# A change to a kernel

A Trainium2 kernel in Tile. Each change is traced through the code before it is run; then its result is given, and at the end why.

## The kernel

This version passes the check below. Parts that the changes do not touch are left out, as marked.

~~~python
from contextlib import ExitStack
from itertools import chain
from types import SimpleNamespace
import concourse.bass as bass
import concourse.tile as tile
from concourse import mybir
from concourse.bass_utils import run_bass_kernel_spmd
from concourse.masks import make_identity, make_upper_triangular
from concourse._compat import with_exitstack
F32 = mybir.dt.float32
BF16 = mybir.dt.bfloat16
I32 = mybir.dt.int32
# ... lines 13 to 15 left out
PSUM = bass.MemoryType.PSUM
DRAM = bass.MemoryType.DRAM
P = 128
S = 256
NH = 16
D = 8
E = 8
NX = E + 1
FF = 512
NFC = FF // P
PT = 512
TT = PT // P
NK = 124
QB = 64
NQB = S // QB
# ... lines 31 to 36 left out
def bc(ap, axis, n):
    ap = ap.unsqueeze(axis)
    shape = list(ap.shape)
    shape[axis] = n
    return ap.to_broadcast(shape)
@with_exitstack
def model_kernel(ctx: ExitStack, tc: tile.TileContext, a: dict, out: bass.AP):
    nc = tc.nc
    B = a["x"].shape[0]
    T = B * S
    NT = T // P
    NP = T // PT
    NEARLY = NP // 2
    CAP = 2 * ((T + E - 1) // E)
# ... lines 51 to 54 left out
    const = ctx.enter_context(tc.tile_pool(name="const", bufs=1))
    dram = ctx.enter_context(tc.tile_pool(name="scratch", bufs=1, space=DRAM))
    NB = 2 * T // TB + E
    disp0 = dram.tile([NB * TB, P], F32, name="disp0")
    moe0 = dram.tile([NB * TB, P], F32, name="moe0")
    part = dram.tile([NP, P, 2, TT, P], F32, name="part")
    x1 = dram.tile([NP, P, TT, P], F32, name="x1")
    disp = dram.tile([E * CAP, P], F32, name="disp")
    moe = dram.tile([E * CAP, P], F32, name="moe")
    ident = const.tile([P, P], F32, name="ident")
    make_identity(nc, ident)
    identb = const.tile([P, P], BF16, name="identb")
    nc.vector.tensor_copy(identb, ident)
# ... lines 68 to 70 left out
    nc.gpsimd.iota(riota, [[-1, E]], base=E, channel_multiplier=0,
                   allow_small_or_imprecise_dtypes=True)
    hmask = const.tile([P, 4], F32, name="hmask")
    nc.sync.dma_start(hmask, a["hmask"])
    xn = const.tile([P, NT, P], F32, name="xn")
    logit = const.tile([P, NT, E], F32, name="logit")
    tri = const.tile([P, P], F32, name="tri")
    make_upper_triangular(nc, tri, val=1.0, diag=True)
# ... lines 79 to 91 left out
    def layernorm(pool, src, dst, n):
# ... lines 93 to 101 left out
        for i in range(n):
            nc.vector.tensor_scalar(dst[:, i, :], src[:, i, :], mv[:, i, 0:1], rs[:, i : i + 1],
                                    ALU.subtract, ALU.mult)
    def top2(pool, lg, n):
        ri = bc(riota, 1, n)
        found = []
        cur = lg
        for k in range(2):
# ... lines 110 to 112 left out
            nc.vector.tensor_tensor(eq, cur, bc(m, 2, E), ALU.is_equal)
            nc.vector.tensor_tensor(eq, eq, ri, ALU.mult)
# ... lines 115 to 117 left out
            nc.vector.tensor_tensor(oh, ri, bc(r, 2, E), ALU.is_equal)
            found.append((m, r, oh))
            if k == 0:
                rest = pool.tile([P, n, E], F32, tag="tkrest", name="tkrest")
                nc.vector.scalar_tensor_tensor(rest, oh, -OFF, lg, ALU.mult, ALU.add)
                cur = rest
        return found
    def counted(rp, pool, tag, oh0, oh1):
        NK2 = 2 * NT
        ohs = rp.tile([P, E, 2, NT], F32, name=f"{tag}ohs")
        for k, oh in enumerate((oh0, oh1)):
            nc.vector.tensor_copy(ohs[:, :, k, :], oh.rearrange("p n e -> p e n"))
        ohf = ohs.rearrange("p e k n -> p e (k n)")
        pst = pool(f"{tag}tot")
        for e in range(E):
            nc.tensor.matmul(pst[:NK2, e : e + 1], lhsT=ohf[:, e, :], rhs=ones[:, 0:1],
                             start=True, stop=True)
        tot = rp.tile([P, E], F32, name=f"{tag}tot")
        nc.vector.tensor_copy(tot[:NK2], pst[:NK2, :E])
        totb = rp.tile([P, E, P], F32, name=f"{tag}totb")
        nc.vector.tensor_copy(totb[:NK2], bc(tot[:NK2], 2, P))
        pos = []
        for i in range(2):
            ps = pool(f"{tag}pos").rearrange("p (e n) -> p e n", n=P)
            for e in range(4):
                o = ps[:, e, :NK2]
                nc.tensor.matmul(o, lhsT=tri, rhs=ohf[:, 4 * i + e, :], start=True, stop=False)
                nc.tensor.matmul(o, lhsT=totb[:NK2, 4 * i + e, :], rhs=stri[:NK2, :NK2],
                                 start=False, stop=True)
            pos.append(ps)
        return ohf, tot, pos
# ... lines 149 to 168 stand in the diff
        nc.scalar.dma_start(gw, a["gate_w"])
        nc.scalar.dma_start(gb, a["bias"].partition_broadcast(P))
        xs = []
        def load(p):
            x = wk.tile([P, TT, P], F32, tag="x", name="x", bufs=4)
            nc.sync.dma_start(x, xin[:, p * TT : (p + 1) * TT, :])
# ... lines 175 to 180 stand in the diff
        nc.scalar.dma_start(upb, a["sb_up"])
        nc.scalar.dma_start(dnb, a["sb_down"].partition_broadcast(P))
        nc.vector.tensor_scalar(dnb, dnb, 0.1, None, ALU.mult)
        vzs = []
        for n in range(2):
            vz = w0.tile([P, 2, NH, 32], F32, name=f"vz{n}")
            nc.gpsimd.memset(vz, 0.0)
            vzs.append(vz)
        zero = w0.tile([P, 256], F32, name="zero")
        nc.gpsimd.memset(zero, 0.0)
        def clear(rows):
            n, step = rows.shape[0], 256
            for i in range(0, n, step):
                m = min(step, n - i)
                nc.sync.dma_start(rows[i : i + m, :].rearrange("(p s) d -> p (s d)", p=P),
                                  zero[:, : m // P * P])
        def mm_tile(name):
            return ps_m.tile([P, 512], F32, tag="mm", name=name)
        def begin(p, x):
            t = slice(p * TT, (p + 1) * TT)
            layernorm(wk, x, xn[:, t, :], TT)
# ... lines 202 to 212 stand in the diff
        for p in range(NP):
            if p + 2 < NP:
                x.append(load(p + 2))
            if p == 1:
                clear(disp0)
            begin(p, x[p])
        nc.sync.dma_start(wqkvo, a["wqkvo"])
        nc.sync.dma_start(keymask, a["keymask"])
        nc.sync.dma_start(ob, a["o_b"].partition_broadcast(P))
        us = w0.tile([P, 1], F32, name="us")
        nc.sync.dma_start(us, a["unity"].partition_broadcast(P))
        nc.scalar.activation(us, us, AF.Sigmoid)
        nc.vector.tensor_scalar(us, us, D ** -0.5, None, ALU.mult)
        nc.vector.tensor_scalar(qscale, hmask, us, None, ALU.mult)
        with ExitStack() as cr:
            rp = cr.enter_context(tc.tile_pool(name="rp0", bufs=1))
            (_, _, oh0), (_, _, oh1) = top2(rp, logit, NT)
            ohf, tot, pos = counted(rp, mm_tile, "g", oh0, oh1)
            psn = mm_tile("psn")
            nc.tensor.matmul(psn[:, :E], lhsT=ones[: 2 * NT, :], rhs=tot[: 2 * NT], start=True, stop=True)
            NJ = T // TB
            starts = rp.tile([P, NJ], F32, name="starts")
            nc.gpsimd.iota(starts, [[TB, NJ]], base=0, channel_multiplier=0,
                           allow_small_or_imprecise_dtypes=True)
            more = rp.tile([P, E, NJ], F32, name="more")
            nc.vector.tensor_tensor(more, bc(psn[:, :E], 2, NJ), bc(starts, 1, E), ALU.is_gt)
            nb = rp.tile([P, E], F32, name="nb")
            nc.vector.tensor_reduce(nb, more, AX.X, ALU.add)
            ends = nb
            for d in (1, 2, 4):
                e2 = rp.tile([P, E], F32, name=f"ends{d}")
                nc.vector.tensor_copy(e2[:, :d], ends[:, :d])
                nc.vector.tensor_tensor(e2[:, d:], ends[:, d:], ends[:, : E - d], ALU.add)
                ends = e2
            base = rp.tile([P, E], F32, name="base")
            nc.vector.tensor_tensor(base, ends, nb, ALU.subtract)
            nc.vector.tensor_scalar(base, base, float(TB), -1.0, ALU.mult, ALU.add)
            own = rp.tile([P, E, 2 * NT], F32, name="own")
            for e in range(E):
                nc.vector.scalar_tensor_tensor(own[:, e, :], pos[e // 4][:, e % 4, : 2 * NT],
                                               base[:, e : e + 1], ohf[:, e, :], ALU.add, ALU.mult)
            slot = rp.tile([P, 2 * NT], F32, name="slot")
            nc.vector.tensor_reduce(slot, own.rearrange("p e n -> p n e"), AX.X, ALU.add)
            nc.vector.tensor_copy(slot0.rearrange("p k n -> p (k n)"), slot)
            blk = rp.tile([P, NB], F32, name="blk")
            nc.gpsimd.iota(blk, [[1, NB]], base=0, channel_multiplier=0,
                           allow_small_or_imprecise_dtypes=True)
            row = rp.tile([P, 1], F32, name="row")
            nc.gpsimd.iota(row, [[0, 1]], base=0, channel_multiplier=1,
                           allow_small_or_imprecise_dtypes=True)
            ex0 = rp.tile([P, NB], F32, name="ex0")
            nc.vector.tensor_scalar(ex0, blk, ends[:, 0:1], None, ALU.is_ge)
            for e in range(1, E - 1):
                nc.vector.scalar_tensor_tensor(ex0, blk, ends[:, e : e + 1], ex0, ALU.is_ge, ALU.add)
            nc.vector.tensor_scalar(ex0, ex0, float(P), row, ALU.mult, ALU.add)
# ... lines 268 to 270 left out
            for k, oh in enumerate((oh0, oh1)):
                nc.vector.tensor_tensor(oh, oh, sc, ALU.mult)
                nc.vector.tensor_reduce(gate0[:, k, :], oh, AX.X, ALU.add)
            den = rp.tile([P, NT], F32, name="den")
            nc.vector.tensor_tensor(den, gate0[:, 0, :], gate0[:, 1, :], ALU.add)
            nc.vector.tensor_scalar(den, den, 1e-6, None, ALU.add)
            nc.vector.reciprocal(den, den)
            nc.vector.tensor_scalar(den, den, 0.1, None, ALU.mult)
            nc.vector.tensor_tensor(gate0, gate0, bc(den, 1, 2), ALU.mult)
        ce = c0.enter_context(ExitStack())
        ek = ce.enter_context(tc.tile_pool(name="ek0", bufs=2))
        def dispatch():
            for n in range(NT):
                for k in range(2):
                    nc.gpsimd.indirect_dma_start(
                        out=disp0[:, :],
                        out_offset=bass.IndirectOffsetOnAxis(ap=slot0[:, k, n : n + 1], axis=0),
# ... lines 288 to 354 stand in the diff
            dn = mm_tile("dn").rearrange("p (i c) -> p i c", i=TT)
            for i in range(TT):
                for f in range(NFC):
                    nc.tensor.matmul(dn[:, i, :], lhsT=hs[:, f, i * P : (i + 1) * P],
                                     rhs=dnw[:, f, :], start=(f == 0), stop=(f == NFC - 1))
                if i < TT - 1:
# ... lines 361 to 391 stand in the diff
                out=wt, out_offset=None, in_=a["wexp"][:, :],
                in_offset=bass.IndirectOffsetOnAxis(ap=wrow[:, i : i + 1], axis=0),
            )
            xd = ek.tile([P, TB // P, P], F32, tag="xd", name="xd", bufs=4)
            nc.sync.dma_start(xd, disp0[i * TB : (i + 1) * TB, :].rearrange("(p s) d -> p s d", p=P))
            return wt, xd
        def experts():
            got = {i: fetch(i) for i in range(2)}
            last = None
            for i in range(NB + 1):
                if i < NB:
                    if i + 2 < NB:
                        got[i + 2] = fetch(i + 2)
                    wt, xd = got.pop(i)
                    pst = mm_tile("xdt")
                    for s in range(TB // P):
                        nc.tensor.transpose(pst[:, s * P : (s + 1) * P], xd[:, s, :], ident)
                    xdT = ek.tile([P, TB], F32, tag="xdT", name="xdT")
                    nc.vector.tensor_copy(xdT, pst[:, :TB])
                    yield
                    ha = ek.tile([P, NFC, TB], F32, tag="ha", name="ha", bufs=3)
                    for h in range(2):
                        psu = mm_tile("eup")
                        for f in (2 * h, 2 * h + 1):
                            pu = psu[:, (f % 2) * TB : (f % 2 + 1) * TB]
# ... lines 417 to 420 left out
                        yield
                if last is not None:
                    j, wl, hl = last
                    psd = mm_tile("edn")[:, :TB].rearrange("p (s c) -> p s c", s=TB // P)
# ... lines 425 to 430 left out
                    nc.vector.tensor_tensor(od, psd, bc(wl[:, NW - P : NW], 1, TB // P), ALU.add)
                    nc.sync.dma_start(moe0[j * TB : (j + 1) * TB, :].rearrange("(p s) d -> p s d", p=P), od)
                    yield
                if i < NB:
                    last = (i, wt, ha)
        def combine0(p):
            t = slice(p * TT, (p + 1) * TT)
            x = load(p)
            so = bk.tile([P, 2, TT, P], F32, tag="soin", name="soin")
            nc.sync.dma_start(so, part[p])
# ... lines 441 to 448 left out
            yield
            acc = so[:, 1]
            for i in range(TT):
                for k in range(2):
                    nc.vector.scalar_tensor_tensor(acc[:, i, :], rows[:, k, i, :],
                                                   gate0[:, k, p * TT + i : p * TT + i + 1],
                                                   acc[:, i, :], ALU.mult, ALU.add)
            mx = wk.tile([P, TT], F32, tag="mx", name="mx")
            nc.vector.tensor_reduce(mx, acc, AX.X, ALU.max, apply_absolute_value=True)
            nc.vector.tensor_scalar(mx, mx, 1e-6, None, ALU.add)
            nc.vector.reciprocal(mx, mx)
            yield
            nc.vector.tensor_tensor(acc, acc, bc(mx, 2, P), ALU.mult)
            nc.scalar.activation(acc, acc, AF.Silu)
            nc.gpsimd.tensor_tensor(acc, acc, so[:, 0], ALU.mult)
            nc.gpsimd.tensor_tensor(x, x, acc, ALU.add)
            nc.sync.dma_start(x1[p], x)
            yield
            layernorm(wk, x, xn[:, t, :], TT)
            yield
            pst1 = mm_tile("pst1")
            for i in range(TT):
                nc.tensor.transpose(pst1[:, i * P : (i + 1) * P], xn[:, p * TT + i, :], ident)
            xnT1 = wk.tile([P, PT], F32, tag="xnT1", name="xnT1")
            nc.scalar.copy(xnT1, pst1)
            yield
            psl = mm_tile("psl")
            pl = psl[:, : TT * E].rearrange("p (i e) -> p i e", e=E)
            for i in range(TT):
                nc.tensor.matmul(pl[:, i, :], lhsT=xnT1[:, i * P : (i + 1) * P], rhs=wg1,
                                 start=True, stop=True)
            nc.vector.tensor_copy(logit[:, t, :], pl)
            yield
# ... lines 482 to 493 stand in the diff
                    pass
                clear(disp)
            if p == 5 * NP // 8:
                for _ in blocks:
# ... lines 498 to 511 stand in the diff
                if n % 2:
# ... lines 513 to 519 stand in the diff
            for _ in combine0(p):
                pass
    res = ctx.enter_context(tc.tile_pool(name="res1", bufs=1))
    w1 = res.tile([P, E, FF], F32, name="w1")
    w2 = res.tile([P, E, NFC, P], F32, name="w2")
    b1 = res.tile([P, E, NFC], F32, name="b1")
    b2 = res.tile([P, E, P], F32, name="b2")
    nc.sync.dma_start(b1, a["b1"])
    nc.sync.dma_start(b2, a["b2"].partition_broadcast(P))
    for e in range(E):
        nc.sync.dma_start(w1[:, e, :], a["w1"][:, e, :])
        nc.sync.dma_start(w2[:, e], a["w2"][:, e])
    sres = res.tile([P, max(1, NEARLY) * TT, P], F32, name="sres")
    with ExitStack() as cr:
        rp = cr.enter_context(tc.tile_pool(name="rp", bufs=1))
        ps_r = cr.enter_context(tc.tile_pool(name="ps_r", bufs=3, space=PSUM))
        NK2 = 2 * NT
        (m0, r0, oh0), (_, r1, oh1) = top2(rp, logit, NT)
        rs = rp.tile([P, 2, NT], F32, name="rs")
        for k, r in enumerate((r0, r1)):
            nc.vector.tensor_copy(rs[:, k, :], r)
        ohf, _, pos = counted(rp, lambda name: ps_r.tile([P, 512], F32, tag="r", name=name),
                              "h", oh0, oh1)
        own = rp.tile([P, E, NK2], F32, name="own")
        for i in range(2):
            nc.vector.tensor_tensor(own[:, 4 * i : 4 * i + 4, :], pos[i][:, :, :NK2],
                                    ohf[:, 4 * i : 4 * i + 4, :], ALU.mult)
        loc = rp.tile([P, 2, NT], F32, name="loc")
        locf = loc.rearrange("p k n -> p (k n)")
        nc.vector.tensor_reduce(locf, own.rearrange("p e n -> p n e"), AX.X, ALU.add)
# ... lines 550 to 552 left out
        nc.vector.tensor_scalar(slot, rs, -float(CAP), float(E * CAP - 1), ALU.mult, ALU.add)
        nc.vector.tensor_scalar(loc, loc, float(CAP), None, ALU.min)
        nc.vector.tensor_tensor(slot, slot, loc, ALU.add)
        nc.vector.tensor_copy(gidx, slot)
        drop = rp.tile([P, 2, NT], F32, name="drop")
        nc.vector.tensor_scalar(drop, valid, -SKIP, SKIP, ALU.mult, ALU.add)
        nc.vector.tensor_tensor(slot, slot, drop, ALU.add)
        nc.vector.tensor_copy(sidx, slot)
        ex = rp.tile([P, NT, E], F32, name="ex")
        nc.vector.tensor_tensor(ex, logit, bc(m0, 2, E), ALU.subtract)
        nc.scalar.activation(ex, ex, AF.Exp)
        z = rp.tile([P, NT], F32, name="z")
        nc.vector.tensor_reduce(z, ex, AX.X, ALU.add)
        nc.vector.reciprocal(z, z)
        nc.vector.tensor_tensor(ex, ex, bc(z, 2, E), ALU.mult)
        for k, oh in enumerate((oh0, oh1)):
            nc.vector.tensor_tensor(oh, oh, ex, ALU.mult)
            nc.vector.tensor_reduce(gate[:, k, :], oh, AX.X, ALU.add)
        nc.vector.tensor_tensor(z, gate[:, 0, :], gate[:, 1, :], ALU.add)
        nc.vector.reciprocal(z, z)
        nc.vector.tensor_tensor(gate, gate, bc(z, 1, 2), ALU.mult)
        nc.vector.tensor_tensor(gate, gate, valid, ALU.mult)
    for k in range(2):
        for n in range(NT):
            nc.gpsimd.indirect_dma_start(
                out=disp[:, :],
                out_offset=bass.IndirectOffsetOnAxis(ap=sidx[:, k, n : n + 1], axis=0),
                in_=xn[:, n, :], in_offset=None,
                bounds_check=E * CAP - 1, oob_is_err=False,
            )
    class Attention:
        def __init__(self, c, name, pairs):
            self.ak = c.enter_context(tc.tile_pool(name=f"ak{name}", bufs=2))
            self.pa = c.enter_context(tc.tile_pool(name=f"pa{name}", bufs=2, space=PSUM))
            self.pa1 = c.enter_context(tc.tile_pool(name=f"pb{name}", bufs=1, space=PSUM))
            self.seqs = [(p, b, dst) for p, dst in pairs for b in range(2)]
            self.steps = self.all()
        def pm(self, name):
            return self.pa1.tile([P, 512], F32, tag="pm", name=name)
        def prepare(self, p, b):
            ak = self.ak
            t0 = p * TT + 2 * b
            pst = self.pm("apst")
            for i in range(2):
                nc.tensor.transpose(pst[:, i * P : (i + 1) * P], xn[:, t0 + i, :], ident)
            xT = ak.tile([P, S], F32, tag="axT", name="axT")
            nc.scalar.copy(xT, pst[:, :S])
            xk = ak.tile([P, NQB, NK], F32, tag="axk", name="axk")
            grp = xT.rearrange("p (n f) -> p n f", f=4)
            nc.vector.tensor_copy(xk[:, :, 0:QB], bc(grp[:, :, 0], 1, NQB))
            for i in range(NQB):
                nc.gpsimd.tensor_copy(xk[:, i, QB:NK].rearrange("p (n f) -> p n f", f=3),
                                      grp[:, GROUP0[i] : GROUP0[i] + 20, 1:4])
            yield
            psq = self.pm("apsq")
            nc.tensor.matmul(psq[:, :S], lhsT=wqkvo[:, 0, :], rhs=xT, start=True, stop=True)
            qm = ak.tile([P, 4, S], F32, tag="aqm", name="aqm")
            for j in range(4):
                nc.scalar.activation(qm[:, j, :], psq[:, :S], AF.Copy, scale=qscale[:, j : j + 1])
            yield
            psk = self.pm("apsk")
            nc.tensor.matmul(psk[:, : NQB * NK], lhsT=wqkvo[:, 1, :],
                             rhs=xk.rearrange("p i k -> p (i k)"), start=True, stop=True)
            kT = ak.tile([P, NQB, NK], F32, tag="akT", name="akT")
            nc.scalar.copy(kT.rearrange("p i k -> p (i k)"), psk[:, : NQB * NK])
            yield
            psv = self.pm("apsv")
            for i in range(NQB):
                nc.tensor.matmul(psv[:NK, i * P : (i + 1) * P], lhsT=xk[:, i, :], rhs=wqkvo[:, 2, :],
                                 start=True, stop=True)
            va = ak.tile([P, NQB, NH, D + 1], F32, tag="ava", name="ava")
            nc.gpsimd.memset(va[:NK, :, :, D : D + 1], 1.0)
            for i in range(NQB):
                nc.vector.tensor_copy(va[:NK, i, :, 0:D],
                                      psv[:NK, i * P : (i + 1) * P].rearrange("k (h d) -> k h d", d=D))
            self.ready = qm, kT, va
        def scores(self, qm, kT, st, g, pr):
            views = []
            for w in range(2):
                sc = self.pa.tile([P, 512], F32, tag="psc", name="apsc", bufs=4)[:, : 4 * NK]
                nc.tensor.matmul(sc, lhsT=identb, rhs=keymask[:, st].rearrange("p j k -> p (j k)"),
                                 start=True, stop=False)
                views.append(sc)
            for u in range(2):
                i = 2 * st + u
                for j in range(4):
                    for w in range(2):
                        r = slice(32 * (g + w), 32 * (g + w) + 32)
                        nc.tensor.matmul(views[w][u * QB : (u + 1) * QB, j * NK : (j + 1) * NK],
                                         lhsT=qm[r, j, i * QB : (i + 1) * QB], rhs=kT[r, i, :],
                                         start=False, stop=(j == 3))
            for w in range(2):
                sv = views[w].rearrange("p (j k) -> p j k", j=4)
                to = pr[:, 4 * (g + w) : 4 * (g + w) + 4, :]
                mx = self.ak.tile([P, 4], F32, tag="amx", name="amx", bufs=4)
                nc.vector.tensor_reduce(mx, sv, AX.X, ALU.max)
                nc.vector.tensor_tensor(to, sv, bc(mx, 2, NK), ALU.subtract)
                nc.scalar.activation(to, to, AF.Exp)
        def values(self, va, st, g, pr, avv):
            psT = self.pa.tile([P, 4, P], F32, tag="psT", name="apsT")
            for j in range(4):
                nc.tensor.transpose(psT[:NK, j, :], pr[:, 4 * g + j, :], ident)
            pT = self.ak.tile([P, 4, P], F32, tag="apT", name="apT", bufs=3)
            nc.scalar.copy(pT[:NK], psT[:NK])
            yield
            for j in range(4):
                h = 4 * g + j
                for u in range(2):
                    nc.tensor.matmul(avv[u * QB : (u + 1) * QB, h, :],
                                     lhsT=pT[:NK, j, u * QB : (u + 1) * QB],
                                     rhs=va[:NK, 2 * st + u, h, :], start=True, stop=True)
        def project(self, avv, dst):
            ak = self.ak
            rd = ak.tile([P, NH], F32, tag="ard", name="ard")
            nc.vector.reciprocal(rd, avv[:, :, D])
            o = ak.tile([P, P], F32, tag="ao", name="ao")
            nc.vector.tensor_tensor(o.rearrange("p (h d) -> p h d", d=D), avv[:, :, 0:D],
                                    bc(rd, 2, D), ALU.mult)
            yield
            pso = self.pm("apso")
            nc.tensor.transpose(pso[:, :P], o, ident)
            oT = ak.tile([P, P], F32, tag="aoT", name="aoT")
            nc.scalar.copy(oT, pso[:, :P])
            yield
            psf = self.pm("apsf")
            nc.tensor.matmul(psf[:, :P], lhsT=oT, rhs=wqkvo[:, 3, :], start=True, stop=True)
            nc.vector.tensor_tensor(dst, psf[:, :P], ob, ALU.add)
        def stack_values(self, va, st, pr, dst):
            av = self.pa1.tile([P, 512], F32, tag="pav", name="apav")
            avv = av[:, : NH * (D + 1)].rearrange("p (h d) -> p h d", d=D + 1)
            for g in range(4):
                yield from self.values(va, st, g, pr, avv)
            yield from self.project(avv, dst)
        def all(self):
            for _ in self.prepare(*self.seqs[0][:2]):
                pass
            last = iter(())
            for n, (p, b, dst) in enumerate(self.seqs):
                qm, kT, va = self.ready
                if dst is None:
                    dst = self.late[p]
                ahead = iter(())
                for st in range(2):
                    pr = self.ak.tile([P, NH, NK], F32, tag="apr", name="apr")
                    if st and n + 1 < len(self.seqs):
                        ahead = self.prepare(*self.seqs[n + 1][:2])
                    for g in (0, 2):
                        self.scores(qm, kT, st, g, pr)
                        for _ in range(3):
                            next(last, None)
                            next(ahead, None)
                    for _ in last:
                        next(ahead, None)
                    for _ in ahead:
                        pass
                    last = self.stack_values(va, st, pr, dst[:, 2 * b + st, :])
                    yield
            for _ in last:
                pass
    if NEARLY:
        with ExitStack() as ca:
            pairs = [(p, sres[:, p * TT : (p + 1) * TT, :]) for p in range(NEARLY)]
            for _ in Attention(ca, "a", pairs).steps:
                pass
    with ExitStack() as cm:
        mk = cm.enter_context(tc.tile_pool(name="mk", bufs=2))
        pm = cm.enter_context(tc.tile_pool(name="pm", bufs=2, space=PSUM))
        def up(e, row):
            xd = mk.tile([P, NS, P], F32, tag="xd", name="xd", bufs=4)
            nc.sync.dma_start(xd, disp[row : row + MT, :].rearrange("(p s) d -> p s d", p=P))
            pst = pm.tile([P, 512], F32, tag="mt", name="mpst")
            for s in range(NS):
                nc.tensor.transpose(pst[:, s * P : (s + 1) * P], xd[:, s, :], ident)
            xdT = mk.tile([P, MT], F32, tag="xdT", name="xdT")
            nc.vector.tensor_copy(xdT, pst[:, :MT])
            yield
            hd = mk.tile([P, NFC, MT], F32, tag="hd", name="hd")
            for f in range(NFC):
                psu = pm.tile([P, 512], F32, tag="mu", name="mpsu", bufs=3)
                nc.tensor.matmul(psu[:, :MT], lhsT=w1[:, e, f * P : (f + 1) * P], rhs=xdT,
                                 start=True, stop=True)
                if f % 2:
                    nc.vector.tensor_scalar(hd[:, f, :], psu[:, :MT], b1[:, e, f : f + 1], 0.0,
                                            ALU.add, ALU.max)
                else:
                    nc.scalar.activation(hd[:, f, :], psu[:, :MT], AF.Relu, bias=b1[:, e, f : f + 1])
            yield hd
        def down(e, row, hd):
# ... lines 741 to 745 left out
            od = mk.tile([P, NS, P], F32, tag="od", name="od", bufs=3)
            nc.vector.tensor_tensor(od, psd[:, :NS, :], bc(b2[:, e, :], 1, NS), ALU.add)
# ... lines 748 to 750 left out
        next(ups[0])
        last = None
        for n, r in enumerate(rows):
            hd = next(ups[n])
            if n + 1 < len(rows):
                next(ups[n + 1])
            if last is not None:
                down(*last)
            last = (*r, hd)
        down(*last)
    with ExitStack() as cb:
        bk = cb.enter_context(tc.tile_pool(name="bk", bufs=3))
        def combine(p, s):
# ... lines 764 to 775 left out
            for i in range(TT):
                n = p * TT + i
                nc.vector.tensor_scalar(y[:, i, :], rows[:, 0, i, :], gate[:, 0, n : n + 1], None, ALU.mult)
                nc.vector.scalar_tensor_tensor(y[:, i, :], rows[:, 1, i, :], gate[:, 1, n : n + 1],
                                               y[:, i, :], ALU.mult, ALU.add)
            nc.scalar.activation(y, y, AF.Silu)
            nc.vector.tensor_tensor(y, y, s, ALU.mult)
            nc.vector.tensor_tensor(y, y, x, ALU.add)
            nc.sync.dma_start(outv[:, p * TT : (p + 1) * TT, :], y)
        late = range(NEARLY, NP)
        att = Attention(cb, "b", [(p, None) for p in late])
        att.late = {}
        steps = att.steps
        early = list(range(NEARLY))
        held = None
        for p in late:
            att.late[p] = bk.tile([P, TT, P], F32, tag="s1", name="s1")
            for _ in range(4):
                next(steps)
            if early:
                q = early.pop(0)
                combine(q, sres[:, q * TT : (q + 1) * TT, :])
            if held is not None:
                combine(held, att.late[held])
            held = p
        for _ in steps:
            pass
        combine(held, att.late[held])
def _layout(i):
    import ml_dtypes
    import numpy as np
    def own(v):
        return np.ascontiguousarray(v)
    f32 = np.float32
# ... lines 810 to 826 stand in the diff
        keys = np.concatenate([
            np.arange(0, S, 4),
            (4 * (GROUP0[b] + np.arange(20))[:, None] + np.arange(1, 4)[None, :]).ravel(),
        ])
        query = b * QB + np.arange(QB)
        allowed = (keys[None, :] % 4 == 0) | (np.abs(query[:, None] - keys[None, :]) <= 8)
        u = b % 2
        keymask[b // 2, u * QB : (u + 1) * QB] = np.where(allowed, 0.0, -OFF)[:, None, :]
    wexp = np.concatenate([
        np.asarray(i[F0 + "up_w"]),
        np.asarray(i[F0 + "down_w"]).reshape(E, NFC, P, P).transpose(0, 2, 1, 3).reshape(E, P, NFC * P),
        np.asarray(i[F0 + "up_b"]).reshape(E, NFC, P).transpose(0, 2, 1),
        np.broadcast_to(np.asarray(i[F0 + "down_b"])[:, None, :], (E, P, P)),
    ], 2).reshape(E * P, NW)
    return {
# ... lines 842 to 848 stand in the diff
        "wexp": own(wexp),
        "sw_up": own(i[F0 + "sw_up"]),
        "sw_down": own(np.asarray(i[F0 + "sw_down"]).reshape(NFC, P, P).transpose(1, 0, 2)),
        "sb_up": own(np.asarray(i[F0 + "sb_up"]).reshape(NFC, P).T),
        "sb_down": own(i[F0 + "sb_down"]),
        "wqkvo": own(np.stack([np.asarray(i[L1 + n]) for n in ("q_w", "k_w", "v_w", "o_w")], 1)),
        "o_b": own(i[L1 + "o_b"]),
        "unity": own(np.asarray(i[L1 + "unity_scale"]).reshape(1)),
        "keymask": own(keymask.transpose(1, 0, 2, 3)).astype(ml_dtypes.bfloat16),
        "wg1": own(i[F1 + "wg"]),
        "w1": own(np.asarray(i[F1 + "w1"]).transpose(1, 0, 2)),
        "b1": own(np.asarray(i[F1 + "b1"]).reshape(E, NFC, P).transpose(2, 0, 1)),
        "w2": own(np.asarray(i[F1 + "w2"]).reshape(E, NFC, P, P).transpose(2, 0, 1, 3)),
        "b2": own(i[F1 + "b2"]),
# ... lines 863 to 875 left out
~~~

## The check

Each version is built for the chip and then run in the instruction-level simulator with its race detector on. The run must end, and the outputs must be finite and agree with the reference within bounds. A version can fail by a data race, a semaphore race, a deadlock, NaN or inf, wrong values, a read of memory that it has not written, or a refusal by the build. The simulator fills memory that was never written with NaN and refuses most reads of bytes that still belong to an earlier tile. Tile gives a tile its slot at its first write; tiles of one tag take their slots in the order in which the code first writes them, while other ready work may be reordered; a deadlock over slots is found when the kernel is built.

## Change 1, to the kernel above

~~~diff
--- before.py
+++ after.py
@@ -149,20 +149,21 @@
     with ExitStack() as c0:
         w0 = c0.enter_context(tc.tile_pool(name="w0", bufs=1))
         wk = c0.enter_context(tc.tile_pool(name="wk0", bufs=2))
-        hk = c0.enter_context(tc.tile_pool(name="hk0", bufs=3))
-        ps_s = c0.enter_context(tc.tile_pool(name="ps_s", bufs=2, space=PSUM))
+        ps_t = c0.enter_context(tc.tile_pool(name="ps_t", bufs=2, space=PSUM))
+        ps_p = c0.enter_context(tc.tile_pool(name="ps_p", bufs=1, space=PSUM))
         ps_m = c0.enter_context(tc.tile_pool(name="ps_m", bufs=3, space=PSUM))
         ps_1 = c0.enter_context(tc.tile_pool(name="ps_1", bufs=1, space=PSUM))
-        wproj = w0.tile([P, NX, P], F32, name="wproj")
+        wproj = w0.tile([P, 5, P], F32, name="wproj")
         wout = w0.tile([P, P], F32, name="wout")
-        cs = w0.tile([P, 2, S], F32, name="cs")
+        cs = w0.tile([P, 2, 2, D], F32, name="cs")
         gw = w0.tile([P, E], F32, name="gw")
         gb = w0.tile([P, E], F32, name="gb")
         upw = w0.tile([P, FF], F32, name="upw")
         dnw = w0.tile([P, NFC, P], F32, name="dnw")
         upb = w0.tile([P, NFC], F32, name="upb")
         dnb = w0.tile([P, P], F32, name="dnb")
-        xnT = w0.tile([P, NP, PT], F32, name="xnT")
+        smask = w0.tile([P, NH // 2, 2, 32], F32, name="smask")
+        dmask = w0.tile([P, P], F32, name="dmask")
         gate0 = w0.tile([P, 2, NT], F32, name="gate0")
         slot0 = w0.tile([P, 2, NT], I32, name="slot0")
         wrow = w0.tile([P, NB], I32, name="wrow")
@@ -175,6 +176,8 @@
             return x
         nc.scalar.dma_start(wproj, a["wproj"])
         nc.scalar.dma_start(cs, a["cs"])
+        nc.scalar.dma_start(smask, a["smask"])
+        nc.vector.tensor_scalar(dmask, tri, 1.0 / (D * D), None, ALU.mult)
         nc.scalar.dma_start(wout, a["wout"])
         nc.scalar.dma_start(upw, a["sw_up"])
         nc.scalar.dma_start(dnw, a["sw_down"])
@@ -202,11 +205,12 @@
             pst = mm_tile("pst")
             for i in range(TT):
                 nc.tensor.transpose(pst[:, i * P : (i + 1) * P], xn[:, p * TT + i, :], ident)
-            nc.scalar.copy(xnT[:, p, :], pst)
+            xnT = wk.tile([P, PT], F32, tag="xnT", name="xnT")
+            nc.scalar.copy(xnT, pst)
             psg = mm_tile("psg")
             pg = psg[:, : TT * E].rearrange("p (i e) -> p i e", e=E)
             for i in range(TT):
-                nc.tensor.matmul(pg[:, i, :], lhsT=xnT[:, p, i * P : (i + 1) * P], rhs=gw,
+                nc.tensor.matmul(pg[:, i, :], lhsT=xnT[:, i * P : (i + 1) * P], rhs=gw,
                                  start=True, stop=True)
             nc.vector.tensor_tensor(logit[:, t, :], pg, bc(gb, 1, TT), ALU.add)
         x = [load(p) for p in range(2)]
@@ -288,67 +292,103 @@
                         in_=xn[:, n, :], in_offset=None,
                     )
                     yield
-        def project(xT, vz):
-            rot = []
-            for t in range(4):
-                psp = mm_tile("psp")
-                for u in range(2):
-                    nc.tensor.matmul(psp[:, u * S : (u + 1) * S], lhsT=wproj[:, 2 * t + u, :],
-                                     rhs=xT, start=True, stop=True)
-                tu = wk.tile([P, 2, S], F32, tag="tu", name="tu")
-                nc.vector.tensor_tensor(tu, psp.rearrange("p (u s) -> p u s", u=2), cs, ALU.mult)
-                r = wk.tile([P, S], F32, tag=f"rot{t}", name=f"rot{t}")
-                nc.gpsimd.tensor_tensor(r, tu[:, 0, :], tu[:, 1, :], ALU.add)
-                if t % 2 == 0:
-                    qm = wk.tile([P, 4, S], F32, tag=f"qm{t}", name=f"qm{t}")
-                    for j in range(4):
-                        nc.vector.tensor_scalar(qm[:, j, :], r, hmask[:, j : j + 1], None, ALU.mult)
-                    r = qm
-                rot.append(r)
+        def prepare(b, seq):
+            p, t0 = b // 2, 2 * b
+            if b % 2 == 0:
+                pst = mm_tile("pxt")
+                for i in range(TT):
+                    nc.tensor.transpose(pst[:, i * P : (i + 1) * P], xn[:, t0 + i, :], ident)
+                xT = wk.tile([P, PT], F32, tag="xT", name="xT")
+                nc.scalar.copy(xT, pst)
+                xTs[p] = xT
+            xT = xTs[p]
+            yield
             psv = mm_tile("psv")
-            for i in range(2):
-                nc.tensor.matmul(psv[:, i * P : (i + 1) * P], lhsT=xT[:, i * P : (i + 1) * P],
-                                 rhs=wproj[:, E, :], start=True, stop=True)
+            cols = [slice((b % 2) * S + c * P, (b % 2) * S + (c + 1) * P) for c in range(2)]
+            for c in range(2):
+                nc.tensor.matmul(psv[:, c * P : (c + 1) * P], lhsT=xT[:, cols[c]], rhs=wproj[:, 4, :],
+                                 start=True, stop=True)
+            v = wk.tile([P, P], F32, tag="v", name="v")
+            nc.scalar.copy(v, psv[:, :P])
             pv = psv[:, : 2 * P].rearrange("p (i g j d) -> p i g j d", i=2, g=4, j=4)
+            vz = vzs[b % 2]
             vv = vz.rearrange("p i (g j) (k d) -> p i g j k d", g=4, k=4)
             for j in range(4):
-                for i in range(2):
-                    nc.scalar.copy(vv[:, i, :, j, j, :], pv[:, i, :, j, :])
-            return (*rot, vz)
-        def pattern(q1, k1, q2, k2, g, j):
-            sps = [[ps_s.tile([P, 512], F32, tag=f"s{n}", name=f"s{n}") for n in range(2)]
-                   for _ in range(2)]
-            for n, (q, k) in enumerate(((q1, k1), (q2, k2))):
-                for cut, keys, queries in ((slice(0, S), slice(0, P), slice(0, S)),
-                                           (slice(S, S + P), slice(P, S), slice(P, S))):
-                    for w in range(2):
-                        r = slice(32 * (g + w), 32 * (g + w) + 32)
-                        nc.tensor.matmul(sps[w][n][:, cut], lhsT=k[r, keys], rhs=q[r, j, queries],
-                                         start=True, stop=True)
-            pats = []
+                nc.scalar.copy(vv[:, :, :, j, j, :], pv[:, :, :, j, :])
+            seq.vz, seq.feat = vz, []
+            yield
+            for c in range(2):
+                psp = mm_tile("psp")
+                nc.tensor.matmul(psp, lhsT=xT[:, cols[c]],
+                                 rhs=wproj[:, 0:4, :].rearrange("p t c -> p (t c)"),
+                                 start=True, stop=True)
+                tu = wk.tile([P, 2, 4 * P], F32, tag="tu", name="tu")
+                for u in range(2):
+                    nc.vector.tensor_tensor(tu[:, u].rearrange("p (g d) -> p g d", d=D),
+                                            psp.rearrange("p (g d) -> p g d", d=D),
+                                            bc(cs[:, u, c, :], 1, 4 * NH), ALU.mult)
+                yield
+                r = wk.tile([P, 4, NH, D], F32, tag="rot", name="rot")
+                rv = r.rearrange("p t h (u d) -> p (t h) u d", u=2)
+                tv = tu.rearrange("p n (g u d) -> p n g u d", u=2, d=D // 2)
+                for u in range(2):
+                    nc.vector.tensor_tensor(rv[:, :, u, :], tv[:, 0, :, u, :], tv[:, 1, :, 1 - u, :],
+                                            ALU.add)
+                f = wk.tile([P, 2, NH * D * D], F32, tag="feat", name="feat", bufs=3)
+                for n, eng in ((1, nc.gpsimd), (0, nc.vector)):
+                    eng.tensor_tensor(f[:, n].rearrange("p (h i j) -> p h i j", i=D, j=D),
+                                      bc(r[:, n], 3, D), bc(r[:, 2 + n], 2, D), ALU.mult)
+                seq.feat.append(f)
+                yield
+            pss = mm_tile("pss").rearrange("p (m w c) -> p m w c", w=2, c=32)
+            v4 = v.rearrange("p (w g c) -> p g w c", w=2, g=2)
+            for m in range(NH // 2):
+                nc.tensor.matmul(pss[:, m], lhsT=seq.feat[0][:, 1, m * P : (m + 1) * P],
+                                 rhs=v4[:, m // 4], start=True, stop=True)
+            seq.state = wk.tile([P, NH // 2, 2, 32], F32, tag="state", name="state")
+            nc.vector.tensor_tensor(seq.state, pss, smask, ALU.mult)
+            yield
+        def turn(seq, m):
+            pst = ps_t.tile([P, 512], F32, tag="t", name="ptr").rearrange("p (n c) -> p n c", n=4)
+            for n in range(2):
+                for c in range(2):
+                    nc.tensor.transpose(pst[:, 2 * n + c], seq.feat[c][:, n, m * P : (m + 1) * P], ident)
+            qk = wk.tile([P, 4, P], F32, tag="qk", name="qk", bufs=3)
+            nc.scalar.copy(qk, pst)
+            return qk
+        pp = ps_p.tile([P, 2, 2, 2, P], F32, name="pp")
+        turns = [0]
+        def pattern(qk):
+            pat = wk.tile([P, 2, 2, P], F32, tag="pat", name="pat", bufs=4)
+            psp = pp[:, :, turns[0] % 2]
+            turns[0] += 1
+            for c in range(2):
+                for w in range(2):
+                    r = slice(64 * w, 64 * w + 64)
+                    nc.tensor.matmul(psp[:, w, c], lhsT=qk[r, 2 + c], rhs=qk[r, c],
+                                     start=True, stop=True)
+            nc.vector.tensor_tensor(pat, psp, bc(bc(dmask, 1, 2), 1, 2), ALU.mult)
+            return pat
+        def values(y, seq, ms, done):
+            first = ms[0] == 0
+            last = ms[1] == NH // 2 - 1
             for w in range(2):
-                ss = hk.tile([P, 3, P], F32, tag="ss", name="ss")
-                nc.scalar.activation(ss.rearrange("p i c -> p (i c)"), sps[w][0][:, : 3 * P],
-                                     AF.Copy, scale=1.0 / (D * D))
-                nc.gpsimd.affine_select(ss[:, 0:3:2, :], ss[:, 0:3:2, :], [[0, 2], [1, P]],
-                                        ALU.is_ge, 0.0, base=0, channel_multiplier=-1)
-                pat = hk.tile([P, 3, P], F32, tag="pat", name="pat")
-                nc.vector.tensor_tensor(pat, sps[w][1][:, : 3 * P].rearrange("p (i c) -> p i c", i=3),
-                                        ss, ALU.mult)
-                pats.append((4 * (g + w) + j, pat))
-            return pats
-        def values(y, vz, pats):
-            for i, cut in ((0, slice(0, S)), (1, slice(P, S))):
-                for h, pat in pats:
-                    g, j = h // 4, h % 4
-                    nc.tensor.matmul(y[32 * g : 32 * g + 32, cut], lhsT=vz[:, i, h, :],
-                                     rhs=pat[:, 2 * i : 2 + i, :].rearrange("p i c -> p (i c)"),
-                                     start=(j == 0 and i == 0), stop=(j == 3 and i == 1))
+                for m in ms:
+                    g = 2 * w + m // 4
+                    nc.tensor.matmul(y[32 * g : 32 * g + 32, P:S], lhsT=seq.state[64 * w : 64 * w + 64, m, w],
+                                     rhs=done[m][0][64 * w : 64 * w + 64, 1], start=first, stop=False)
+            for c in range(2):
+                for w in range(2):
+                    for m in ms:
+                        g = 2 * w + m // 4
+                        nc.tensor.matmul(y[32 * g : 32 * g + 32, c * P : (c + 1) * P],
+                                         lhsT=seq.vz[:, c, m + 8 * w, :], rhs=done[m][1][:, w, c],
+                                         start=False, stop=last and c == 1)
         def shared(p, so):
             hs = wk.tile([P, NFC, PT], F32, tag="hs", name="hs")
             for f in range(NFC):
                 psu = mm_tile("psu")
-                nc.tensor.matmul(psu, lhsT=upw[:, f * P : (f + 1) * P], rhs=xnT[:, p, :],
+                nc.tensor.matmul(psu, lhsT=upw[:, f * P : (f + 1) * P], rhs=xTs[p],
                                  start=True, stop=True)
                 nc.scalar.activation(hs[:, f, :], psu, AF.Gelu, bias=upb[:, f : f + 1])
                 yield
@@ -361,31 +401,61 @@
                     yield
             nc.vector.scalar_tensor_tensor(so[:, 1], dn, 0.1, bc(dnb, 1, TT), ALU.mult, ALU.add)
             yield
-        def attention0(p, so):
-            parts = [project(xnT[:, p, 0:S], vzs[0]), None]
-            yield
-            for b in range(2):
-                q1, k1, q2, k2, v = parts[b]
-                y = ps_1.tile([P, S], F32, tag="y", name="y")
-                last = None
-                for n in range(8):
-                    pats = pattern(q1, k1, q2, k2, 2 * (n // 4), n % 4)
+        def outward(b, y):
+            p = b // 2
+            yT = wk.tile([P, S], F32, tag="yT", name="yT")
+            nc.scalar.copy(yT, y)
+            yield
+            pso = mm_tile("pso")
+            for i in range(2):
+                nc.tensor.matmul(pso[:, i * P : (i + 1) * P], lhsT=yT[:, i * P : (i + 1) * P],
+                                 rhs=wout, start=True, stop=True)
+            nc.scalar.copy(sos[p][:, 0, 2 * (b % 2) : 2 * (b % 2) + 2, :],
+                           pso[:, : 2 * P].rearrange("p (i c) -> p i c", i=2))
+            if b % 2:
+                nc.sync.dma_start(part[p], sos[p])
+            yield
+        def attention0():
+            order = (0, 4, 1, 5, 2, 6, 3, 7)
+            seqs = [SimpleNamespace() for _ in range(B)]
+            for _ in prepare(0, seqs[0]):
+                pass
+            ahead = turn(seqs[0], 0)
+            owed = []
+            tail = iter(())
+            for b in range(B):
+                seq = seqs[b]
+                nxt = prepare(b + 1, seqs[b + 1]) if b + 1 < B else iter(())
+                y = None
+                done = {}
+                for n, m in enumerate(order):
+                    qk = ahead
+                    if n < 7:
+                        ahead = turn(seq, order[n + 1])
+                    elif b + 1 < B:
+                        for _ in nxt:
+                            pass
+                        ahead = turn(seqs[b + 1], 0)
+                    done[m] = (qk, pattern(qk))
+                    next(nxt, None)
+                    if n % 2 == 0 and owed:
+                        owed.pop()()
+                    else:
+                        next(tail, None)
+                    if n % 2:
+                        if n == 1:
+                            y = ps_1.tile([P, S], F32, tag="y", name="y")
+                        def pay(y=y, seq=seq, ms=order[n - 1 : n + 1], done=done, b=b, end=(n == 7)):
+                            nonlocal tail
+                            values(y, seq, ms, done)
+                            if end:
+                                tail = outward(b, y)
+                                next(tail)
+                        owed.append(pay)
                     yield
-                    if last is not None:
-                        values(y, v, last)
-                    last = pats
-                    if n == 5 and b == 0:
-                        parts[1] = project(xnT[:, p, S : 2 * S], vzs[1])
-                values(y, v, last)
-                yT = wk.tile([P, S], F32, tag="yT", name="yT")
-                nc.scalar.copy(yT, y)
-                yield
-                pso = mm_tile("pso")
-                for i in range(2):
-                    nc.tensor.matmul(pso[:, i * P : (i + 1) * P], lhsT=yT[:, i * P : (i + 1) * P],
-                                     rhs=wout, start=True, stop=True)
-                nc.scalar.copy(so[:, 0, 2 * b : 2 * b + 2, :],
-                               pso[:, : 2 * P].rearrange("p (i c) -> p i c", i=2))
+            owed.pop()()
+            for _ in tail:
+                pass
         def fetch(i):
             wt = ek.tile([P, NW], F32, tag="wt", name="wt", bufs=3)
             nc.gpsimd.indirect_dma_start(
@@ -482,12 +552,15 @@
         def some(g, n):
             for _ in range(n):
                 next(g, None)
+        xTs, sos = {}, {}
         rows_out = dispatch()
         blocks = experts()
+        steps = attention0()
         done = 0
         waiting = iter(())
         for p in range(NP):
             so = wk.tile([P, 2, TT, P], F32, tag="so", name="so")
+            sos[p] = so
             sh = shared(p, so)
             if p == NP // 4:
                 for _ in rows_out:
@@ -498,14 +571,15 @@
                     pass
                 ce.close()
                 bk = c0.enter_context(tc.tile_pool(name="bk0", bufs=2))
-            for n, _ in enumerate(attention0(p, so)):
+            for n in range(16):
+                next(steps)
                 if p < NP // 4:
                     some(rows_out, 2)
                 elif p < 5 * NP // 8:
                     some(blocks, 3)
                 else:
                     for _ in range(2):
-                        if next(waiting, True) and done < p:
+                        if next(waiting, True) and done < p - (n < 4):
                             waiting = combine0(done)
                             done += 1
                             next(waiting)
@@ -513,7 +587,8 @@
                     some(sh, 1)
             for _ in sh:
                 pass
-            nc.sync.dma_start(part[p], so)
+        for _ in steps:
+            pass
         for _ in waiting:
             pass
         for p in range(done, NP):
@@ -810,17 +885,19 @@
     L0, L1 = "L0_attn_", "L1_attn_"
     F0, F1 = "L0_ffn_", "L1_ffn_"
     feature = np.arange(P)
-    partner = feature // D * D + (feature % D + D // 2) % D
-    proj = []
-    for n in ("Wq1", "Wk1", "Wq2", "Wk2"):
-        w = np.asarray(i[L0 + n])
-        proj += [w.T, w[partner].T]
+    turned = (np.arange(NH).reshape(2, NH // 2).T.reshape(NH, 1) * D + np.arange(D)).ravel()
+    proj = [np.asarray(i[L0 + n])[turned].T for n in ("Wq1", "Wk1", "Wq2", "Wk2")]
     proj.append(np.asarray(i[L0 + "Wv"]).T)
     inv = (f32(1) / f32(10000.0) ** (np.arange(0, D, 2, dtype=f32) / f32(D))).astype(f32)
     angle = np.arange(S, dtype=f32)[:, None] * inv[None, :]
-    cos = np.cos(angle).astype(ml_dtypes.bfloat16).astype(f32)[:, feature % 4].T
-    sin = np.sin(angle).astype(ml_dtypes.bfloat16).astype(f32)[:, feature % 4].T
-    sin = np.where((feature % D < D // 2)[:, None], sin, -sin)
+    cos = np.cos(angle).astype(ml_dtypes.bfloat16).astype(f32)
+    sin = np.sin(angle).astype(ml_dtypes.bfloat16).astype(f32)
+    cs = np.stack([np.concatenate([cos, cos], 1), np.concatenate([-sin, sin], 1)])
+    cs = cs.reshape(2, 2, P, D).transpose(2, 0, 1, 3)
+    smask = np.zeros((P, NH // 2, 2, 32), f32)
+    for m in range(NH // 2):
+        for w in range(2):
+            smask[64 * w : 64 * w + 64, m, w, m % 4 * D : (m % 4 + 1) * D] = 1.0 / (D * D)
     hmask = (feature[:, None] // D % 4 == np.arange(4)[None, :]).astype(f32)
     keymask = np.zeros((NQB // 2, P, 4, NK), f32)
     for b in range(NQB):
@@ -842,7 +919,8 @@
         "x": own(i[L0 + "x"]),
         "wproj": own(np.stack(proj, 1)),
         "wout": own(np.asarray(i[L0 + "Wout"]).T),
-        "cs": own(np.stack([cos, sin], 1)),
+        "cs": own(cs),
+        "smask": smask,
         "hmask": hmask,
         "gate_w": own(i[F0 + "gate_w"]),
         "bias": own(i[F0 + "bias"]),
~~~

### Trace

1. Hunks in order.
- Pools: `hk` and `ps_s` go; `ps_t` (bufs 2) and `ps_p` (bufs 1) come. `wproj` becomes [P,5,P], `cs` [P,2,2,D]; `smask` and `dmask` are new; the resident `xnT` goes.
- Load of `smask`; `dmask = tri/64`.
- `begin`: `xnT` becomes a `wk` tile.
- `project`, `pattern`, `values` give way to `prepare`, `turn`, `pattern`, `values`, with tags xT, v, tu, rot, feat, state, qk, pat and the tile `pp`; `shared` reads `xTs[p]`.
- `outward` and one `attention0` over all B sequences; the store of `part[p]` moves into `outward`.
- Main loop: `next(steps)` 16 times per p; condition `done < p - (n < 4)`.
- Host: `turned`, new `cs`, `smask`.

2. PSUM space. `ps_t` takes 2 banks. `pp` holds 2·2·2·128 floats = 4096 bytes, 2 banks. `ps_m` takes 3, `ps_1` 1. The total is 8 of 8.

3. Row tiles. In `pattern`, w=0 contracts rows 0..63 and w=1 rows 64..127. The leading free index of `pp` is w, at 2048 bytes per step, so the two row tiles write different banks. The two parities share each bank, where Tile serializes the VectorE read against TensorE writes.

In `values` the state matmuls also use two row tiles: `seq.state[64*w:64*w+64, m, w]`, all into the one bank of `y`. With ms=(0,4), w=0 writes g=0,1 and w=1 writes g=2,3. The Trainium skill, "PSUM — Partial Sum Buffer", measures the collision for row tiles in one bank and quadrant, and these quadrants differ. It also quotes a rule that different row tiles may not use one bank at once, so a bank-wide check could object. The vz matmul that follows for (c=0, w=0, m=0) writes quadrant 0 right after the row tile that wrote quadrant 3, with K=128. This risk stays open.

4. Accumulation in `y`. Pairs are (0,4), (1,5), (2,6), (3,7). For the first pair `start=first` is true on four matmuls, each in its own quadrant, columns 128..255. Each clears its quadrant's bits across the bank. The c=0 matmuls with `start=False` find clear bits in columns 0..127 and overwrite; c=1 adds. Later pairs add everywhere. In the last pair `stop=last and c == 1` falls on one matmul per quadrant, the final one there. `y` is complete before `nc.scalar.copy(yT, y)`.

5. Arithmetic of the rotation. `tu[:,0]=x·[cos,cos]`, `tu[:,1]=x·[-sin,sin]`. For u=0, `r = x_lo·cos + tv[1, u=1] = x_lo·cos + x_hi·sin`. For u=1, `r = x_hi·cos − x_lo·sin`. The removed code gave `x·cos + partner·(+sin for the low half, −sin for the high)`, which is the same. `cs.reshape(2,2,P,D).transpose(2,0,1,3)` is [P,u,c,D], as `cs[:, u, c, :]` reads it.

6. Head order. `turned` lists heads 0,8,1,9,…, so slot 2m+w is head m+8w. `f[:,0]` is q1⊗q2 (t=0,2) and `f[:,1]` is k1⊗k2 (t=1,3). A 128-column slice m holds w=0 in rows 0..63. Head m+8w has h//4 = 2w+m//4 = g and h%4 = m%4, which matches `vz[:, c, m + 8*w]`. `v4[:, m//4]` picks column `(2w + m//4)·32`; `smask` keeps the diagonal w block and columns (m%4)·8, scaled 1/64. `pst` index 2n+c puts q at 0,1 and k at 2,3; the state term uses q of chunk 1 (`[..., 1]`). `pat` is [key, query], and `dmask` from an upper triangle with diagonal keeps key ≤ query, as the removed `affine_select` did.

7. Order of generators. `prepare` yields 7 times: Y1 after xT, Y2 after v and vz, Y3..Y6 for the chunks, Y7 after state. `nxt` advances once for n=0..6 and is drained at n=7. Is `xTs[p]` set before `shared(p)` runs? `shared` is lazy. For p=0, `next(steps)` at n=0 runs `prepare(0)` first; the `if p == NP // 4` branch does not advance `sh`. For p≥1, `prepare(2p)` wrote it during sequence 2p−1.

8. Slots, traced for sequence b.
- xT (2): xT(p+1) is written in the second half of p and needs xT(p−1), whose readers ended with `for _ in sh` of p−1.
- feat (3): feat(b+1,0) at n=3 takes the third slot. feat(b+1,1) at n=5 needs feat(b,0), last read by `turn(seq, order[7])` traced at n=6. Is this a cycle? The GpSimd and VectorE writes wait on transposes traced later. That turn needs a `ps_t` slot (freed by ScalarE) and a qk slot, step below. The matmuls `pss`, which read feat(b+1,0), come at n=6 after that turn. Tile's scheduler assigns the slot as it orders, so the turn and its feeders can go ahead of the stalled write.
- qk (3): `done[m]` keeps qk until `values`. At n=0: qk0 exists, qk1 is written. At n=1: qk2. At n=2: `turn` writes qk3, and `values` of pair (qk0,qk1) is traced just after. qk3 needs qk0's slot, released after `values` reads `done[0][0]`. `values` needs pat0, pat1, state, vz and `y`, none of which depends on qk3; the transposes for qk3 land in `ps_t` and only the ScalarE copy stalls. At n=0 of the next sequence, the copy into qk waits on the owed `values`, and `yT` follows it. Nothing in `values` needs a later qk.
- Back to feat: the n=6 turn's copy waits on `values` of pair n=4,5, which needs pat5, traced before the feat write at n=5. No cycle forms.
- pat (4): at n=2, pat0..2 live; at n=4, pat2..4.
- state (2): state(b+1) at n=6 needs state(b−1), finished at n=0 of b.
- v, tu, rot are consumed within `prepare`.

9. `vzs[(b+1)%2]` is rewritten at n=1 of b; its last reader, the final `values` of b−1, is traced at n=0. The order is right.

10. `y` (1 slot): copied to yT at n=0 via `next(tail)`, new tile first written at n=2. The tail finishes at n=1 of the next sequence.

11. `part[p−1]` is stored at n=1 of p. `combine0(done)` needs `done < p−1` while n<4, and `done < p` after, so it loads only stored parts. The last tail runs in `for _ in steps`. `so` (2 slots): so(p) needs so(p−2), stored during p−1.

12. `xn`. `combine0(done)` overwrites tiles of `done < p`; `prepare` reads xn for p+1 or p earlier. No stale read arises.

13. Operands. The ScalarE copy into `vv[:, :, :, j, j, :]` has three free dims; `pat`, `psp` and the broadcast `dmask` have three, with one PSUM input. GpSimd reads `r` in SBUF only. `v4[:, m//4]` is a 64-column strided moving operand. `bc(r[:, n], 3, D)` gives [P,16,8,8].

14. SBUF. feat adds 24 KiB, qk 6, pat 8, tu 8, rot 4, xT and xnT 8, state 4; the resident `xnT`, qm tiles and `hk` go. The batch size is left out, so no total can be formed.

15. Weighing. No certain fault was found. The riskiest new access is the pair of row tiles writing the bank of `y`, closed by `g = 2 * w + m // 4`, which separates quadrants. Next come the late releases of qk and feat, and `start=False` first writes. The forecast is a pass, with a bank conflict or build deadlock as the residual risks.

Verdict before the run: it passes the check (chance of passing: 62 in 100).

### Result

The version passed the check.

## Why change 1 passed

A near version failed with a data race:

~~~text
PsumBankConflict: PSUM bank conflict (core 0): PE WRITE(ppt_943) and the earlier PE WRITE(ppt_943) both use PSUM bank 2, partitions 0-31, and nothing orders them: the earlier instruction is PE instruction #184 and engine PE is only synchronized with PE instructions through #179. PSUM collision: two Tensor Engine matmuls from different row tiles (stationary operands at SBUF partitions 0 and 64, tiling mode 64x128) write the same PSUM bank quadrant (partitions 0-127 and 0-127) without ordering. The PE array runs different row tiles of one tiling mode concurrently; on trn2 this is NRT error 1004 (PSUM_COLLISION) at 4 or more fp32 columns per matmul and silently wrong sums at 1-2 columns.
[cut]
~~~

From that version to this one:

~~~diff
--- before.py
+++ after.py
@@ -151,5 +151,5 @@
         wk = c0.enter_context(tc.tile_pool(name="wk0", bufs=2))
         ps_t = c0.enter_context(tc.tile_pool(name="ps_t", bufs=2, space=PSUM))
-        ps_p = c0.enter_context(tc.tile_pool(name="ps_p", bufs=2, space=PSUM))
+        ps_p = c0.enter_context(tc.tile_pool(name="ps_p", bufs=1, space=PSUM))
         ps_m = c0.enter_context(tc.tile_pool(name="ps_m", bufs=3, space=PSUM))
         ps_1 = c0.enter_context(tc.tile_pool(name="ps_1", bufs=1, space=PSUM))
@@ -357,13 +357,16 @@
             nc.scalar.copy(qk, pst)
             return qk
+        pp = ps_p.tile([P, 2, 2, 2, P], F32, name="pp")
+        turns = [0]
         def pattern(qk):
-            psp = ps_p.tile([P, 512], F32, tag="p", name="ppt").rearrange("p (n c) -> p n c", n=4)
+            pat = wk.tile([P, 2, 2, P], F32, tag="pat", name="pat", bufs=4)
+            psp = pp[:, :, turns[0] % 2]
+            turns[0] += 1
             for c in range(2):
                 for w in range(2):
                     r = slice(64 * w, 64 * w + 64)
-                    nc.tensor.matmul(psp[:, 2 * c + w], lhsT=qk[r, 2 + c], rhs=qk[r, c],
+                    nc.tensor.matmul(psp[:, w, c], lhsT=qk[r, 2 + c], rhs=qk[r, c],
                                      start=True, stop=True)
-            pat = wk.tile([P, 4, P], F32, tag="pat", name="pat", bufs=4)
-            nc.vector.tensor_tensor(pat, psp, bc(dmask, 1, 4), ALU.mult)
+            nc.vector.tensor_tensor(pat, psp, bc(bc(dmask, 1, 2), 1, 2), ALU.mult)
             return pat
         def values(y, seq, ms, done):
@@ -380,6 +383,6 @@
                         g = 2 * w + m // 4
                         nc.tensor.matmul(y[32 * g : 32 * g + 32, c * P : (c + 1) * P],
-                                         lhsT=seq.vz[:, c, m + 8 * w, :], rhs=done[m][1][:, 2 * c + w],
-                                         start=first and c == 0, stop=last)
+                                         lhsT=seq.vz[:, c, m + 8 * w, :], rhs=done[m][1][:, w, c],
+                                         start=False, stop=last and c == 1)
         def shared(p, so):
             hs = wk.tile([P, NFC, PT], F32, tag="hs", name="hs")
~~~

The exposed place is `pattern`. With `r = slice(64 * w, 64 * w + 64)`, its matmuls alternate between stationary operands at SBUF partitions 0 and 64, two row tiles, and each writes all 128 PSUM partitions. The rule is in the Trainium skill, "PSUM — Partial Sum Buffer": two TensorE writes from different row tiles of one tiling mode into one bank and quadrant collide. The message states the same rule.

In the near version `ppt` was one [P, 512] tile, a single 2 KiB bank, and `psp[:, 2 * c + w]` put w=0 and w=1 in neighbouring 128-column pieces of it. The message names that tile, the operands at partitions 0 and 64, and outputs on partitions 0-127.

Here `pp = ps_p.tile([P, 2, 2, 2, P], F32, name="pp")` holds 1024 floats per partition, two banks. `pp[:, :, turns[0] % 2]` keeps the first free index for w, and that index steps 512 floats, 2048 bytes. So `psp[:, w, c]` sends each row tile to a bank of its own. `bufs=1` keeps PSUM at 2+2+3+1 = 8 banks.

The state matmuls in `values` also use two row tiles, in the one bank of `y`, but `g = 2 * w + m // 4` gives them different quadrants. Behaviour on a chip: not run.

The trace in hindsight. Step 3 decided it: w steps 2048 bytes in `pp`, so the row tiles of `pattern` write different banks.

Step 8 says "pat5, traced before the feat write at n=5". `pattern(qk)` precedes `next(nxt, None)`, but the qk release that turn needs at n=6 comes from `values` traced later at n=6; the slot is that of the qk of n=4, in the pair n=4,5 that the step names, so the finding stands. 

The pass settles, for the simulator only, the row tiles sharing `y` (steps 3, 15) and `start=False` first writes (step 4); the build settles the late releases of qk and feat (step 8) and SBUF space (step 14). Step 6 assumed the orientation of `tri`, step 8 the scheduler's ordering, step 14 lacked the batch size.

To carry over. When a change splits the contraction into 64-row slices, so that matmuls take stationary operands from different start partitions, work out the bank and quadrant each one writes. Row tiles of one tiling mode whose outputs cover the same partitions need different banks, or a wait or an explicit drain between them, so check the byte step of the index that selects the row tile.
